# A change to a kernel

A Trainium2 kernel in raw Bass for eight cores. Each change is traced through the code before it is run; then its result is given, and at the end why.

## The inputs

From the reference program:

~~~python
kernel_name = 'mk_xattn_seq_d2_seqx_r8_94ce6d'
~~~

The reference program's inputs, by name, type and shape, before any split over the cores:

~~~text
x: float32 [4, 256, 256]
ctx_2048: float32 [4, 256, 256]
mask_BxS2_bf1: bool [4, 256]
L0_xattn_Wq: float32 [256, 256]
L0_xattn_Wk: float32 [256, 256]
L0_xattn_Wv: float32 [256, 256]
L0_xattn_Wo: float32 [256, 256]
L0_xattn_ln_gamma: float32 [256]
L0_xattn_ln_beta: float32 [256]
L0_xattn_gate: float32 [1]
L1_xattn_ln1_scale: float32 [256]
L1_xattn_ln1_offset: float32 [256]
L1_xattn_wq1: float32 [256, 2048]
L1_xattn_bq1: float32 [2048]
L1_xattn_wk1: float32 [256, 2048]
L1_xattn_bk1: float32 [2048]
L1_xattn_wv1: float32 [256, 2048]
L1_xattn_bv1: float32 [2048]
L1_xattn_wo1: float32 [2048, 256]
L1_xattn_bo1: float32 [256]
L1_xattn_bias_k1: float32 [1, 1, 16, 128]
L1_xattn_bias_v1: float32 [1, 1, 16, 128]
L1_xattn_ln2_scale: float32 [256]
L1_xattn_ln2_offset: float32 [256]
L1_xattn_wq2: float32 [256, 2048]
L1_xattn_bq2: float32 [2048]
L1_xattn_wk2: float32 [256, 2048]
L1_xattn_bk2: float32 [2048]
L1_xattn_wv2: float32 [256, 2048]
L1_xattn_bv2: float32 [2048]
L1_xattn_wo2: float32 [2048, 256]
L1_xattn_bo2: float32 [256]
L1_xattn_bias_k2: float32 [1, 1, 16, 128]
L1_xattn_bias_v2: float32 [1, 1, 16, 128]
L1_xattn_ln_mlp_scale: float32 [256]
L1_xattn_ln_mlp_offset: float32 [256]
L1_xattn_w_fc1: float32 [256, 1024]
L1_xattn_b_fc1: float32 [1024]
L1_xattn_w_fc2: float32 [1024, 256]
L1_xattn_b_fc2: float32 [256]
~~~

## The kernel

This version passes the check below. Parts that the changes do not touch are left out, as marked.

~~~python
from contextlib import ExitStack
import numpy as np
import concourse.bass as bass
from concourse import mybir
from concourse.alu_op_type import AluOpType as ALU
ACT = mybir.ActivationFunctionType
F32 = mybir.dt.float32
F32R = mybir.dt.float32r
U8 = mybir.dt.uint8
AX_X = mybir.AxisListType.X
P = 128
CORES = 8
BATCH, SEQ, HID = 4, 256, 256
QH = BATCH * SEQ // CORES // P
assert QH == 1
KT = HID // P
TT = SEQ // P
HEADS = 16
EPS = 1e-5
HD0 = HID // HEADS
SLOT0 = 32
HT0 = P // HD0
# ... lines 23 to 26 left out
LAYERS = 2
HD = 128
SCALE = float(HD) ** -0.5
QUAD = 4
QW = QUAD * HD
QUADS = LAYERS * HEADS // QUAD
LQ = HEADS // QUAD
PAIRS = LAYERS * HEADS // 2
LP = HEADS // 2
TOK = SEQ + 1
KW = SEQ + 2
FF = 1024
FT = FF // P
WARM_UP = 10
VSLOTS = 4
PT_SLOTS = 4
WSLOTS = 2
W2_AT, W2_PARTS = 10, 4
C_LN = 0
NORMS = 4
C_GATE = C_LN + NORMS * 2 * KT
C_B1 = C_GATE + 1
C_OWN = C_B1 + FT
C_BQ = C_OWN + G0_PAIR
C_BK = C_BQ + LAYERS * HEADS
C_BIASK = C_BK + LAYERS * HEADS
C_BIASV = C_BIASK + LAYERS * HEADS
C_END = C_BIASV + LAYERS * HEADS
G0 = HEADS // 2
V, K, Q, A = "V", "K", "Q", "A"
GATED_FILL = {1: [(V, 0, 0)], 2: [(V, 0, 1)], 3: [(K, 0)], 4: [(K, 1)], 5: [(V, 1, 0)], 6: [(V, 1, 1)], 7: [(K, 2)],
              8: [(K, 3)], 9: [(V, 2, 0)]}
END_FILL = [
# ... lines 60 to 63 left out
STEP_FILL = {
# ... lines 65 to 67 left out
BETA_AT = {2: -8, 3: -5, 4: 0, 5: 1, 6: 7, 7: 9}
GATED_AT = -(G0 + 3)
ACT_HI = {-12: [(V, 0, 0), (V, 0, 1)], -11: [(K, 0, 0)], -10: [(K, 0, 1)], -9: [(V, 1, 0)], -8: [(V, 1, 1)],
# ... lines 71 to 75 left out
POOL_LO = {-12: [(V, 0, 1)], -11: [(K, 0, 0)], -10: [(K, 0, 1)], -9: [(V, 1, 0)],
# ... lines 77 to 95 left out
RING = projection_order()
RING_AT = {item: i for i, item in enumerate(RING)}
RING_BANKS = 3
def build_program(nc, x_rows, x_t, ctx_rows, ctx_t, mask_rows, cols, ident_in, w0q, w0k, w0v, w0o,
                  wv, wk, wq, wo, bv_rows, out_rows, w1, w2, out):
    with ExitStack() as ctx:
        def sb(name, shape, dt=F32, on=ctx):
            return on.enter_context(nc.sbuf_tensor(name, shape, dt))
        def sem(name):
            return ctx.enter_context(nc.semaphore(name))
        sc = ctx.enter_context(nc.psum_tensor("sc", [P, 2, 512], F32))
        pt_ps = ctx.enter_context(nc.psum_tensor("pt_ps", [P, 512], F32))
        a_ps = ctx.enter_context(nc.psum_tensor("a_ps", [P, 512], F32))
        o_ps = ctx.enter_context(nc.psum_tensor("o_ps", [P, 512], F32))
        ring = [ctx.enter_context(nc.psum_tensor(f"ring{i}", [P, 512], F32)) for i in range(RING_BANKS)]
        def ring_bank(item):
            return ring[RING_AT[item] % RING_BANKS]
        prm = sb("prm", [P, C_END])
        ident = sb("ident", [P, P])
        x = sb("x", [P, HID])
        xb = sb("xb", [P, HID])
        xn = sb("xn", [P, HID])
        zero, eps = sb("zero", [P, P]), sb("eps", [P, 1])
        hT = sb("hT", [P, KT, P])
        rows_b = sb("rows_b", [P, LAYERS + 1, HID])
        ln_st, ln_mv = sb("ln_st", [P, TT, 6]), sb("ln_mv", [P, TT, 2])
        ln_sd, ln_rstd = sb("ln_sd", [P, TT]), sb("ln_rstd", [P, TT])
        ct_raw = sb("ct_raw", [P, KT, SEQ])
        ctxH, ctxL = sb("ctxH", [P, KT, SEQ], F32R), sb("ctxL", [P, KT, SEQ], F32R)
        unread = sb("unread", [P, 2 * NORMS])
        told = sb("told", [P, 2])
        nb, sm, rs = sb("nb", [P, 2, 2]), sb("sm", [P, 2, 2]), sb("rs", [P, 2, 2])
        pr = sb("pr", [P, 2, 2, KW])
        pt = sb("pt", [P, PT_SLOTS, 512])
        wv_raw, wk_raw, wq_raw = [sb(n, [P, 2, KT * QW]) for n in ("wv_raw", "wk_raw", "wq_raw")]
        wo_raw = sb("wo_raw", [P, QUAD * HID])
        wvH, wvL = sb("wvH", [P, WSLOTS, KT, QW], F32R), sb("wvL", [P, WSLOTS, KT, QW], F32R)
        wkH, wkL = sb("wkH", [P, WSLOTS, KT, QW], F32R), sb("wkL", [P, WSLOTS, KT, QW], F32R)
        woH, woL = sb("woH", [P, 2, QUAD, HID], F32R), sb("woL", [P, 2, QUAD, HID], F32R)
        bv_s, beta_s = sb("bv_s", [QUADS, 2, QW]), sb("beta_s", [QUADS, QW])
        beta = sb("beta", [P, 2, QW])
        beta_rows = nc.dram_tensor("beta_rows", (QUADS, QW), F32).ap()
        kb_d = sb("kb_d", [P, LAYERS * HEADS])
        kb_s = sb("kb_s", [P, LAYERS * HEADS])
        kbH, kbL = sb("kbH", [P, LAYERS * HEADS], F32R), sb("kbL", [P, LAYERS * HEADS], F32R)
        qH, qL = sb("qH", [P, 2, 2, P], F32R), sb("qL", [P, 2, 2, P], F32R)
        kH, kL = sb("kH", [P, VSLOTS, QUAD, KW], F32R), sb("kL", [P, VSLOTS, QUAD, KW], F32R)
        v = sb("v", [P, VSLOTS, TT, QW])
        a_last = sb("a_last", [P, 2, P])
# ... lines 145 to 160 left out
        w1_s = sb("w1_s", [P, KT, FF])
        w2_s, w2H, w2L = sb("w2_s", [P, FT, HID]), sb("w2H", [P, FT, HID], F32R), sb("w2L", [P, FT, HID], F32R)
        gel = wq_raw[:, 0].rearrange("p (f q) -> p f q", q=P)
        gelH, gelL = [t[:, 0].rearrange("p k (f q) -> p (k f) q", q=P) for t in (wvH, wvL)]
        res = sb("res", [P, HID])
        d_crows = [sem(f"d_crows{t}") for t in range(TT)]
        d_xt, d_w0q, d_prm, d_ident, d_w0k, d_w0v, d_w0o = [
            sem("d_" + n) for n in ("xt", "w0q", "prm", "ident", "w0k", "w0v", "w0o")]
        d_ct, d_mask, d_x, d_rows, d_w1, d_w2, d_out = [
            sem("d_" + n) for n in ("ct", "mask", "x", "rows", "w1", "w2", "out")]
        d_wv, d_wk, d_wq, d_beta = [[sem(f"d_{n}{i}") for i in range(2)] for n in ("wv", "wk", "wq", "beta")]
        d_bv, d_rows_out = sem("d_bv"), sem("d_rows_out")
        d_wo = [sem(f"d_wo{h}") for h in range(2)]
        c_hi, c_lo = sem("c_hi"), sem("c_lo")
        wv_hi, wv_lo, wk_hi, wk_lo = [
            [sem(f"{n}{i}") for i in range(WSLOTS)] for n in ("wv_hi", "wv_lo", "wk_hi", "wk_lo")]
        wo_hi, wo_lo = sem("wo_hi"), sem("wo_lo")
        beta_done, kb_diff, kb_scaled, kb_hi, kb_lo, kb_in = [
            sem(n) for n in ("beta_done", "kb_diff", "kb_scaled", "kb_hi", "kb_lo", "kb_in")]
        ln_stat, ln_agg, ln_dev, ln_rs, ln_xn, ln_tr, ln_aff = [
            sem(n) for n in ("ln_stat", "ln_agg", "ln_dev", "ln_rs", "ln_xn", "ln_tr", "ln_aff")]
        consts = sem("consts")
        q0_mm, q0m_hi, q0m_lo, k0_mm, k0_hi, k0_lo, v0_mm, v0_zero, v0_cp = [
            sem(n) for n in ("q0_mm", "q0m_hi", "q0m_lo", "k0_mm", "k0_hi", "k0_lo",
                             "v0_mm", "v0_zero", "v0_cp")]
        mask_s, mask_ready, gate_t, a0_cp, o0_mm = [
            sem(n) for n in ("mask_s", "mask_ready", "gate_t", "a0_cp", "o0_mm")]
        s_mm, s_max, s_exp, s_rs, s_norm, t_mm, pt_cp, pv_mm = [
            sem(n) for n in ("s_mm", "s_max", "s_exp", "s_rs", "s_norm", "t_mm", "pt_cp", "pv_mm")]
        a_hi, a_lo, o_mm, x_add, xb_add = [sem(n) for n in ("a_hi", "a_lo", "o_mm", "x_add", "xb_add")]
        q_mm, q_hi, q_lo, k_mm, k_hi, k_lo, v_mm, v_add = [
            sem(n) for n in ("q_mm", "q_hi", "q_lo", "k_mm", "k_hi", "k_lo", "v_mm", "v_add")]
        f1_mm, f1_gelu, w2_hi, w2_lo, gel_hi, gel_lo, f2_mm, f2_add = [
            sem(n) for n in ("f1_mm", "f1_gelu", "w2_hi", "w2_lo", "gel_hi", "gel_lo", "f2_mm", "f2_add")]
        as_f32 = lambda ap: ap.bitcast(F32)
        def w2_part(tile, i):
            f = FT // W2_PARTS
            return tile[:, i * f:(i + 1) * f, :]
        def context_bank(kt):
            return (ring_bank("LN0"), pt_ps)[kt]
        def gated_head(k, h):
            return k // 2 * HG0 + k % 2 + 2 * h
        def three_passes(pe, dst, lhs, rhs, first, last):
            pe.matmul(dst, lhs[0], rhs[0], start=first, stop=False)
            pe.matmul(dst, lhs[0], rhs[1], start=False, stop=False)
            return pe.matmul(dst, lhs[1], rhs[0], start=False, stop=last)
# ... lines 207 to 220 left out
        def split_count(n, halves):
            return n // WSLOTS * 2 + halves
        def heads_bank(p, h):
            hh = h if p == PAIRS - 1 else p % 2 * 2 + h
            return (ring_bank((A, p)) if p == PAIRS - 1 else a_ps)[:, hh * P:(hh + 1) * P]
        def half(ap, h):
            return ap[:, h * 512:(h + 1) * 512]
        def flat(ap):
            return ap.rearrange("p a b -> p (a b)")
        block = ctx.enter_context(nc.Block())
        @block.sync
        def _(sp):
            def load_wv(n):
                if n >= 2:
                    sp.wait_ge(wv_hi[(n - 2) % WSLOTS], split_count(n - 2, 2))
                    sp.wait_ge(wv_lo[(n - 2) % WSLOTS], split_count(n - 2, 2))
                sp.dma_start(wv_raw[:, n % 2, :], wv[n]).then_inc(d_wv[n % 2], 16)
            def load_wk(n):
                if n >= 2:
                    sp.wait_ge(wk_hi[(n - 2) % WSLOTS], split_count(n - 2, 2))
                    sp.wait_ge(wk_lo[(n - 2) % WSLOTS], split_count(n - 2, 2))
                sp.dma_start(wk_raw[:, n % 2, :], wk[n]).then_inc(d_wk[n % 2], 16)
            def load_beta(n):
                if n >= 2:
                    sp.wait_ge(v_add, TT * (n - 2) + TT)
                if n == 0:
                    sp.wait_ge(d_rows_out, 16)
                src = beta_rows[n]
                sp.dma_start(beta[:, n % 2, :], bass.AP(tensor=src.tensor, offset=src.offset,
                                                        ap=[[0, P], [1, QW]])).then_inc(d_beta[n % 2], 16)
            def load_wq(n):
                if n >= 2:
                    sp.wait_ge(q_mm, 2 * (n - 2) + 2)
                sp.dma_start(wq_raw[:, n % 2, :], wq[n]).then_inc(d_wq[n % 2], 16)
            def load_wo(n, h):
                if n >= 1:
                    sp.wait_ge(wo_hi, 2 * n + h - 1)
                    sp.wait_ge(wo_lo, 2 * n + h - 1)
                sp.dma_start(half(wo_raw, h), half(wo[n], h)).then_inc(d_wo[h], 16)
            def load_w1():
                sp.wait_ge(x_add, 1)
                sp.dma_start(flat(w1_s[:, :, :]), w1).then_inc(d_w1, 16)
            def load_w2():
                sp.wait_ge(x_add, 1)
                sp.dma_start(flat(w2_s[:, :, :]), w2).then_inc(d_w2, 16)
            for t in range(TT):
                sp.dma_start(c_rows[:, t, :], ctx_rows[:, t * HID:(t + 1) * HID]).then_inc(d_crows[t], 16)
            sp.dma_start(ident[:, :], ident_in).then_inc(d_ident, 16)
            sp.dma_start(flat(bv_s[:, :, :]), bv_rows).then_inc(d_bv, 16)
            sp.dma_start(prm[:, :], cols).then_inc(d_prm, 16)
            sp.dma_start(flat(xt_raw[:, :, :]), x_t).then_inc(d_xt, 16)
            sp.dma_start(flat(w0q_s[:, :, :]), w0q).then_inc(d_w0q, 16)
            sp.dma_start(flat(w0k_s[:, :, :]), w0k).then_inc(d_w0k, 16)
            sp.dma_start(mask8[:, :], mask_rows).then_inc(d_mask, 16)
            sp.dma_start(flat(w0v_s[:, :, :]), w0v).then_inc(d_w0v, 16)
            sp.dma_start(flat(ct_raw[:, :, :]), ctx_t).then_inc(d_ct, 16)
            sp.wait_ge(beta_done, 1)
            sp.dma_start(beta_rows, beta_s[:, :]).then_inc(d_rows_out, 16)
            load_wv(0)
            load_wk(0)
            load_wv(1)
            load_beta(0)
            load_wk(1)
            load_beta(1)
            sp.dma_start(flat(w0o_s[:, :, :]), w0o).then_inc(d_w0o, 16)
            sp.dma_start(x[:, :], x_rows).then_inc(d_x, 16)
            sp.dma_start(flat(rows_b[:, :, :]), bass.AP(tensor=out_rows.tensor, offset=out_rows.offset,
                                                        ap=[[0, P], [1, (LAYERS + 1) * HID]])).then_inc(d_rows, 16)
            done_at = {item[:2]: step for step in sorted(POOL_LO) for item in POOL_LO[step]}
            later = [(2 * (n - 1) + h, load_wo, n, h) for n in range(1, QUADS) for h in range(2)]
            for n in range(2, QUADS):
                later += [(done_at[V, n - 2], load_wv, n), (BETA_AT[n], load_beta, n),
                          (done_at[K, n - 2], load_wk, n), (2 * (n - 2) - 1, load_wq, n)]
            later += [(-8, load_wq, 0), (-6, load_wq, 1), (-5, load_wo, 0, 0), (-5, load_wo, 0, 1)]
            later += [(5, load_w2), (7, load_w1)]
            for step, load, *quad in sorted(later, key=lambda entry: entry[0]):
                load(*quad)
            sp.wait_ge(f2_add, 1)
            sp.dma_start(out, res[:, :]).then_inc(d_out, 16)
            sp.wait_ge(d_out, 16)
        @block.tensor
        def _(pe):
            def take_bank(item):
                i = RING_AT[item]
                if i >= RING_BANKS:
                    pe.wait_ge(*released(RING[i - RING_BANKS]))
                return ring_bank(item)
            def norm_transposes(i):
                pe.wait_ge(ln_xn, TT + i)
                for kt in range(KT):
                    mm = pe.transpose(pt_ps[:, kt * P:(kt + 1) * P], xn[:, kt * P:(kt + 1) * P], ident[:, :])
                mm.then_inc(ln_tr, 1)
            def project_v(n, tt):
                dst = take_bank((V, n, tt))
                pe.wait_ge(wv_lo[n % WSLOTS], split_count(n, 2))
                for kt in range(KT):
                    t = slice(tt * P, (tt + 1) * P)
                    w = n % WSLOTS
                    mm = three_passes(pe, dst[:, :], (ctxH[:, kt, t], ctxL[:, kt, t]),
                                      (wvH[:, w, kt, :], wvL[:, w, kt, :]), kt == 0, kt == KT - 1)
                mm.then_inc(v_mm, 1)
            def project_k(p):
                dst = take_bank((K, p))
                n = p // 2
                pe.wait_ge(wk_lo[n % WSLOTS], split_count(n, 2))
                for h in range(2):
                    for kt in range(KT):
                        c = (p % 2 * 2 + h) * HD
                        mm = three_passes(pe, dst[:, h * SEQ:(h + 1) * SEQ],
                                          (wkH[:, n % WSLOTS, kt, c:c + HD], wkL[:, n % WSLOTS, kt, c:c + HD]),
                                          (ctxH[:, kt, :], ctxL[:, kt, :]), kt == 0, kt == KT - 1)
                mm.then_inc(k_mm, 1)
            def project_q(p):
                dst = take_bank((Q, p))
                n = p // 2
                pe.wait_ge(d_wq[n % 2], 16 * (n // 2 + 1))
                pe.wait_ge(ln_aff, KT * (p // LP + 2))
                for h in range(2):
                    for kt in range(KT):
                        c = kt * QW + (p % 2 * 2 + h) * HD
                        mm = pe.matmul(dst[:, h * P:(h + 1) * P], wq_raw[:, n % 2, c:c + HD], hT[:, kt, :],
                                       start=kt == 0, stop=kt == KT - 1)
                mm.then_inc(q_mm, 1)
            def fill(items):
                for item in items:
                    if item[0] == V:
                        project_v(*item[1:])
                    else:
                        project_k(*item[1:])
            def keep_warm(products):
                for _ in range(products):
                    pe.matmul(sc[:, 0, 0:P], zero[:, :], zero[:, :], start=True, stop=True)
            pe.wait_ge(consts, 1)
            keep_warm(WARM_UP)
            pe.wait_ge(d_ident, 16)
            for tt in range(TT):
                pe.wait_ge(ln_xn, tt + 1)
                for kt in range(KT):
                    mm = pe.transpose(context_bank(kt)[:, tt * P:(tt + 1) * P], c_n[:, tt, kt * P:(kt + 1) * P],
                                      ident[:, :])
            mm.then_inc(ln_tr, 1)
            pe.wait_ge(d_xt, 16)
            pe.wait_ge(d_w0q, 16)
# ... lines 364 to 368 left out
            def gated_keys(t):
                if t == 0:
                    pe.wait_ge(d_w0k, 16)
                    pe.wait_ge(ln_aff, KT)
                else:
                    pe.wait_ge(k0_lo, t)
                for kt in range(KT):
                    mm = pe.matmul(ring_bank("K0")[:, t * SEQ:(t + 1) * SEQ], w0k_s[:, kt, t * P:(t + 1) * P],
                                   anT[:, kt, :], start=kt == 0, stop=kt == KT - 1)
                mm.then_inc(k0_mm, 1)
            def gated_rows():
                dst = a_ps
                pe.wait_ge(d_w0v, 16)
                for tt in range(TT):
                    for kt in range(KT):
                        mm = pe.matmul(dst[:, tt * HID:(tt + 1) * HID], anT[:, kt, tt * P:(tt + 1) * P],
                                       w0v_s[:, kt, :], start=kt == 0, stop=kt == KT - 1)
                mm.then_inc(v0_mm, 1)
            def transposes(s):
                pe.wait_ge(s_norm, s + 1)
                if s >= 1:
                    pe.wait_ge(pt_cp, s)
                for h in range(2):
                    for tt in range(TT):
                        c = (h * TT + tt) * P
                        mm = pe.transpose(pt_ps[:, c:c + P], pr[:, s % 2, h, tt * P:(tt + 1) * P], ident[:, :])
                mm.then_inc(t_mm, 1)
# ... lines 396 to 423 left out
            def gated_output(g):
                if g == 0:
                    pe.wait_ge(d_w0o, 16)
                pe.wait_ge(a0_cp, g + 1)
                mm = pe.matmul(o_ps[:, 0:HID], a0[:, g, :], w0o_s[:, g, :], start=g == 0, stop=g == NG0 - 1)
                if g == NG0 - 1:
                    mm.then_inc(o0_mm, 1)
# ... lines 431 to 462 left out
            def values(p):
                n = p // 2
                pe.wait_ge(pt_cp, G0 + p + 1)
                pe.wait_ge(v_add, TT * n + TT)
                if p == 0:
                    pe.wait_ge(a0_cp, NG0)
# ... lines 469 to 472 left out
                for h in range(2):
                    hh = p % 2 * 2 + h
                    for tt in range(TT):
                        mm = pe.matmul(heads_bank(p, h), v[:, n % VSLOTS, tt, hh * HD:(hh + 1) * HD],
                                       pt[:, (G0 + p) % PT_SLOTS, (h * TT + tt) * P:(h * TT + tt + 1) * P],
                                       start=tt == 0, stop=tt == TT - 1)
                mm.then_inc(pv_mm, 1)
            def output(p):
                n = p // 2
                if p == PAIRS - 1:
                    pe.wait_ge(a_hi, 2 * PAIRS)
                    pe.wait_ge(d_wo[1], 16 * QUADS)
                    for h in range(2):
                        mm = pe.matmul(o_ps[:, 0:HID], a_last[:, h, :], wo_raw[:, (2 + h) * HID:(3 + h) * HID],
                                       start=False, stop=h == 1)
                    mm.then_inc(o_mm, 1)
                    return
                pe.wait_ge(a_lo, 2 * p + 2)
                pe.wait_ge(wo_lo, 2 * n + 1 + p % 2)
                if p % LP == 0:
                    pe.wait_ge(x_add, p // LP + 1)
                for h in range(2):
                    hh = p % 2 * 2 + h
                    mm = three_passes(pe, o_ps[:, 0:HID], (aH[:, p % 2, h, :], aL[:, p % 2, h, :]),
                                      (woH[:, n % 2, hh, :], woL[:, n % 2, hh, :]),
                                      p % LP == 0 and h == 0, p % LP == LP - 1 and h == 1)
                mm.then_inc(o_mm, 1)
# ... lines 500 to 532 left out
            output(p - 3)
            pe.wait_ge(xb_add, LAYERS)
            pe.matmul(o_ps[:, 0:HID], ident[:, :], xb[:, :], start=False, stop=False)
            transposes(G0 + p)
            values(p - 1)
            output(p - 2)
            values(p)
            output(p - 1)
            output(p)
            keep_warm(9)
            norm_transposes(NORMS - 1)
            keep_warm(4)
            pe.wait_ge(d_w1, 16)
            for i in range(FT // 2):
                dst = take_bank(("F", i))
                for j in range(2):
                    f = 2 * i + j
                    for kt in range(KT):
                        if f == 0:
                            pe.wait_ge(ln_aff, KT * (NORMS - 1) + kt + 1)
                        mm = pe.matmul(dst[:, j * P:(j + 1) * P], w1_s[:, kt, f * P:(f + 1) * P], hT[:, kt, :],
                                       start=kt == 0, stop=kt == KT - 1)
                mm.then_inc(f1_mm, 1)
            pe.wait_ge(w2_lo, W2_PARTS)
            pe.wait_ge(xb_add, LAYERS + 1)
            for f in range(FT):
                pe.wait_ge(gel_lo, f // 2 + 1)
                mm = three_passes(pe, o_ps[:, 0:HID], (gelH[:, f, :], gelL[:, f, :]), (w2H[:, f, :], w2L[:, f, :]),
                                  f == 0, f == FT - 1)
            mm.then_inc(f2_mm, 1)
        @block.scalar
        def _(act):
            def norm_affine(i, kt, dst, src):
                act.wait_ge(ln_tr, i + 1)
                c = C_LN + i * 2 * KT + kt
                act.activation(dst, src, ACT.Identity, bias=prm[:, c + KT:c + KT + 1],
                               scale=prm[:, c:c + 1]).then_inc(ln_aff, 1)
            def gated_keys_hi(t):
                act.wait_ge(k0_mm, t + 1)
                act.activation(k0H[:, t, :], ring_bank("K0")[:, t * SEQ:(t + 1) * SEQ], ACT.Copy).then_inc(k0_hi, 1)
            def load_table(func, i):
                act.activation(unread[:, i:i + 1], eps[:, :], func)
            def norm_deviation(i):
                tiles = TT if i == 0 else 1
                act.wait_ge(ln_agg, TT + i)
                act.activation(ln_sd[:, 0:tiles], ln_mv[:, 0:tiles, 1], ACT.Sqrt,
                               bias=eps[:, :]).then_inc(ln_dev, 1)
            def splits_hi(step):
                for kind, n, h in ACT_HI.get(step, []):
                    raw, hi, loaded, done, used = {
                        V: (wv_raw, wvH, d_wv, wv_hi, v_mm), K: (wk_raw, wkH, d_wk, wk_hi, k_mm)}[kind]
                    act.wait_ge(loaded[n % 2], 16 * (n // 2 + 1))
                    if n >= WSLOTS:
                        act.wait_ge(used, 2 * (n - WSLOTS) + 2)
                    act.activation(half(flat(hi[:, n % WSLOTS]), h), half(raw[:, n % 2, :], h),
                                   ACT.Copy).then_inc(done[n % WSLOTS], 1)
            def exponentials(s, src, scale, width):
                act.wait_ge(s_max, s + 1)
                if s >= 2:
                    act.wait_ge(t_mm, s - 1)
                    act.wait_ge(s_rs, s - 1)
                for h in range(2):
                    e = act.activation(pr[:, s % 2, h, 0:width], src[:, h, 0:width], ACT.Exp,
                                       bias=nb[:, s % 2, h:h + 1], scale=scale, accum_out=sm[:, s % 2, h:h + 1])
                e.then_inc(s_exp, 1)
            def copy_transposed(s):
                act.wait_ge(t_mm, s + 1)
                if s >= PT_SLOTS:
                    act.wait_ge(pv_mm, s - PT_SLOTS + 1)
                act.activation(pt[:, s % PT_SLOTS, :], pt_ps[:, :], ACT.Copy).then_inc(pt_cp, 1)
            def key_hi(p):
                act.wait_ge(k_mm, p + 1)
                n = p // 2
                if n >= VSLOTS:
                    act.wait_ge(s_mm, G0 + 2 * (n - VSLOTS) + 2)
                act.activation(kH[:, n % VSLOTS, p % 2 * 2:p % 2 * 2 + 2, 0:SEQ],
                               ring_bank((K, p))[:, :].rearrange("p (h t) -> p h t", h=2),
                               ACT.Copy, scale=SCALE).then_inc(k_hi, 1)
            def query_hi(p):
                act.wait_ge(q_mm, p + 1)
                if p >= 2:
                    act.wait_ge(s_mm, G0 + p - 1)
                for h in range(2):
                    c = C_BQ + 2 * p + h
                    act.activation(qH[:, p % 2, h, :], ring_bank((Q, p))[:, h * P:(h + 1) * P], ACT.Identity,
                                   bias=prm[:, c:c + 1]).then_inc(q_hi, 1)
            def values_hi(p):
                act.wait_ge(pv_mm, G0 + p + 1)
                if p >= 2:
                    act.wait_ge(o_mm, p - 1)
                for h in range(2):
                    c = C_BIASV + 2 * p + h
                    dst = aH[:, p % 2, h, :] if p < PAIRS - 1 else a_last[:, h, :]
                    act.activation(dst, heads_bank(p, h), ACT.Identity, bias=prm[:, c:c + 1]).then_inc(a_hi, 1)
            def fill_hi(items):
                for item in items:
                    if item[0] == K:
                        key_hi(item[1])
            act.wait_ge(consts, 2)
            load_table(ACT.Sqrt, 0)
            norm_deviation(0)
            load_table(ACT.Exp, 1)
            act.wait_ge(d_prm, 16)
            act.activation(prm[:, C_GATE:C_GATE + 1], prm[:, C_GATE:C_GATE + 1], ACT.Tanh).then_inc(gate_t, 1)
            act.wait_ge(kb_scaled, 1)
            act.activation(kbH[:, :], kb_s[:, :], ACT.Copy).then_inc(kb_hi, 1)
# ... lines 639 to 644 left out
            for k in range(G0 + 3):
                if k >= 4 and k % 2 == 0:
                    g = (k - 4) // 2
                    act.wait_ge(pv_mm, k - 2)
                    act.activation(a0[:, g, :], a_ps[:, g * P:(g + 1) * P], ACT.Copy).then_inc(a0_cp, 1)
                if 2 <= k < G0 + 2:
                    copy_transposed(k - 2)
# ... lines 652 to 685 left out
            exponentials(G0 + p - 1, sc, 1.0, TOK)
            values_hi(p - 2)
            copy_transposed(G0 + p - 1)
            exponentials(G0 + p, sc, 1.0, TOK)
            copy_transposed(G0 + p)
            values_hi(p - 1)
            values_hi(p)
            load_table(ACT.Sqrt, 2 * NORMS - 2)
            norm_deviation(NORMS - 1)
            load_table(ACT.Gelu, 2 * NORMS - 1)
            for f in range(FT):
                act.wait_ge(f1_mm, f // 2 + 1)
                act.activation(gel[:, f, :], ring_bank(("F", f // 2))[:, f % 2 * P:(f % 2 + 1) * P], ACT.Gelu,
                               bias=prm[:, C_B1 + f:C_B1 + f + 1]).then_inc(f1_gelu, 1)
        @block.vector
        def _(dve):
            def norm(i, srcs, dsts, done):
                for t, src in enumerate(srcs):
                    if i == 0:
                        dve.wait_ge(d_crows[t], 16)
                    dve.bn_stats(ln_st[:, t, :], src).then_inc(ln_stat, 1)
                dve.wait_ge(ln_stat, done + len(srcs))
                for t in range(len(srcs)):
                    dve.bn_aggr(ln_mv[:, t, :], ln_st[:, t, :]).then_inc(ln_agg, 1)
                t = len(srcs)
                dve.wait_ge(ln_dev, i + 1)
                dve.reciprocal(ln_rstd[:, 0:t], ln_sd[:, 0:t]).then_inc(ln_rs, 1)
                dve.wait_ge(ln_rs, i + 1)
                for t, (src, dst) in enumerate(zip(srcs, dsts)):
                    dve.tensor_scalar(dst, src, ln_mv[:, t, 0:1], ln_rstd[:, t:t + 1],
                                      ALU.subtract, ALU.mult).then_inc(ln_xn, 1)
            def maxima(p):
                s = G0 + p
                dve.wait_ge(s_mm, s + 1)
                dve.wait_ge(s_exp, s - 1)
                dve.tensor_reduce(nb[:, s % 2, :], sc[:, :, 0:TOK], AX_X, ALU.max, negate=True).then_inc(s_max, 1)
            def normalise(s):
                dve.wait_ge(s_exp, s + 1)
                dve.reciprocal(rs[:, s % 2, :], sm[:, s % 2, :]).then_inc(s_rs, 1)
                dve.wait_ge(s_rs, s + 1)
                for h in range(2):
                    t = dve.tensor_scalar(pr[:, s % 2, h, 0:SEQ], pr[:, s % 2, h, 0:SEQ],
                                          rs[:, s % 2, h:h + 1], None, ALU.mult, ALU.add, accum_out=told[:, h:h + 1])
                t.then_inc(s_norm, 1)
            def value_add(n, tt):
                dve.wait_ge(v_mm, TT * n + tt + 1)
                dve.wait_ge(d_beta[n % 2], 16 * (n // 2 + 1))
                if n >= VSLOTS:
                    dve.wait_ge(pv_mm, G0 + 2 * (n - VSLOTS) + 2)
                dve.tensor_tensor(v[:, n % VSLOTS, tt, :], ring_bank((V, n, tt))[:, :], beta[:, n % 2, :],
                                  ALU.add).then_inc(v_add, 1)
            def key_lo(p):
                n = p // 2
                dve.wait_ge(k_hi, p + 1)
                hh = p % 2 * 2
                dve.scalar_tensor_tensor(kL[:, n % VSLOTS, hh:hh + 2, 0:SEQ],
                                         ring_bank((K, p))[:, :].rearrange("p (h t) -> p h t", h=2), SCALE,
                                         as_f32(kH[:, n % VSLOTS, hh:hh + 2, 0:SEQ]),
                                         ALU.mult, ALU.subtract).then_inc(k_lo, 1)
            def query_lo(p):
                dve.wait_ge(q_hi, 2 * p + 2)
                for h in range(2):
                    c = C_BQ + 2 * p + h
                    dve.scalar_tensor_tensor(qL[:, p % 2, h, :], ring_bank((Q, p))[:, h * P:(h + 1) * P],
                                             prm[:, c:c + 1], as_f32(qH[:, p % 2, h, :]),
                                             ALU.add, ALU.subtract).then_inc(q_lo, 1)
            def values_lo(p):
                dve.wait_ge(a_hi, 2 * p + 2)
                for h in range(2):
                    c, hh = C_BIASV + 2 * p + h, p % 2 * 2 + h
                    dve.scalar_tensor_tensor(aL[:, p % 2, h, :], a_ps[:, hh * P:(hh + 1) * P], prm[:, c:c + 1],
                                             as_f32(aH[:, p % 2, h, :]), ALU.add, ALU.subtract).then_inc(a_lo, 1)
            def split_wo_hi(n, h):
                dve.wait_ge(d_wo[h], 16 * (n + 1))
                if n >= 2:
                    dve.wait_ge(o_mm, 2 * (n - 2) + 2)
                dve.tensor_copy(half(flat(woH[:, n % 2]), h), half(wo_raw[:, :], h)).then_inc(wo_hi, 1)
            def fill_lo(items):
                for item in items:
                    if item[0] == V:
                        value_add(*item[1:])
                    else:
                        key_lo(item[1])
            def mask_queries():
                src = ring_bank("Q0")[:, 0:KT * P]
                for i in range(G0_PAIR):
                    dve.tensor_scalar(q0mH[:, i, :], src, prm[:, C_OWN + i:C_OWN + i + 1], None,
                                      ALU.mult).then_inc(q0m_hi, 1)
                for i in range(G0_PAIR):
                    dve.wait_ge(q0m_hi, i + 1)
                    dve.scalar_tensor_tensor(q0mL[:, i, :], src, prm[:, C_OWN + i:C_OWN + i + 1],
                                             as_f32(q0mH[:, i, :]), ALU.mult, ALU.subtract).then_inc(q0m_lo, 1)
            def gated_keys_lo(t):
                dve.wait_ge(k0_hi, t + 1)
                dve.tensor_tensor(k0L[:, t, :], ring_bank("K0")[:, t * SEQ:(t + 1) * SEQ], as_f32(k0H[:, t, :]),
                                  ALU.subtract).then_inc(k0_lo, 1)
            def gated_values_copy():
                dve.wait_ge(v0_zero, 1)
                dve.wait_ge(v0_mm, 1)
                dve.tensor_copy(v0p[:, :, :, 0:HD0].rearrange("p t h d -> p (t h) d"),
                                a_ps[:, :].rearrange("p (n d) -> p n d", d=HD0)).then_inc(v0_cp, 1)
            def gated_maxima(k):
                dve.wait_ge(s_mm, k + 1)
                if k >= 2:
                    dve.wait_ge(s_exp, k - 1)
                for h in range(2):
                    t = dve.tensor_tensor_reduce(
                        out=s0[:, k % 2, h, :], in0=sc[:, h, 0:SEQ], in1=maskb[:, :],
                        scale=-1.0, scalar=3.0e38, op0=ALU.add, op1=ALU.min, accum_out=nb[:, k % 2, h:h + 1])
                t.then_inc(s_max, 1)
            dve.memset(zero[:, :], 0.0).then_inc(consts, 1)
            dve.memset(eps[:, :], EPS).then_inc(consts, 1)
            norm(0, [c_rows[:, t, :] for t in range(TT)], [c_n[:, t, :] for t in range(TT)], 0)
            dve.wait_ge(d_prm, 16)
            dve.wait_ge(ln_tr, 1)
            dve.tensor_scalar(anT[:, 1, :], context_bank(1)[:, 0:SEQ], prm[:, C_LN + 1:C_LN + 2],
                              prm[:, C_LN + KT + 1:C_LN + KT + 2], ALU.mult, ALU.add).then_inc(ln_aff, 1)
            dve.wait_ge(q0_mm, 1)
            mask_queries()
# ... lines 805 to 807 left out
            dve.wait_ge(mask_s, 1)
            dve.tensor_scalar(maskb[:, :], maskb[:, :], 1.0, 3.0e38, ALU.subtract, ALU.mult).then_inc(mask_s, 1)
            dve.wait_ge(mask_s, 2)
            dve.tensor_scalar(maskb[:, :], maskb[:, :], 10.0, None, ALU.mult).then_inc(mask_ready, 1)
            dve.wait_ge(mask_ready, 1)
            gated_maxima(0)
            dve.wait_ge(wv_hi[0], 1)
            dve.tensor_tensor(half(flat(wvL[:, 0]), 0), half(wv_raw[:, 0, :], 0), as_f32(half(flat(wvH[:, 0]), 0)),
                              ALU.subtract).then_inc(wv_lo[0], 1)
            gated_values_copy()
            for k in range(G0):
# ... lines 819 to 830 left out
            for l in range(LAYERS):
                first, last = l * LP, (l + 1) * LP - 1
                if l == 0:
                    dve.wait_ge(o0_mm, 1)
                    dve.scalar_tensor_tensor(x[:, :], o_ps[:, 0:HID], prm[:, C_GATE:C_GATE + 1], x[:, :],
                                             ALU.mult, ALU.add).then_inc(x_add, 1)
                else:
                    dve.wait_ge(o_mm, l * LP)
                    dve.wait_ge(xb_add, l)
                    dve.tensor_tensor(x[:, :], o_ps[:, 0:HID], xb[:, :], ALU.add).then_inc(x_add, 1)
                dve.wait_ge(x_add, l + 1)
                norm(l + 1, [x[:, :]], [xn[:, :]], TT + l)
# ... lines 843 to 869 left out
            split_wo_hi((p - 1) // 2, (p - 1) % 2)
            normalise(G0 + p - 1)
            maxima(p)
            fill_lo(STEP_FILL[p - 1])
            values_lo(p - 2)
            normalise(G0 + p)
            fill_lo(STEP_FILL[p])
            values_lo(p - 1)
            dve.wait_ge(o_mm, LAYERS * LP)
            norm(NORMS - 1, [o_ps[:, 0:HID]], [xn[:, :]], TT + LAYERS)
            dve.wait_ge(ln_tr, NORMS)
            c = C_LN + (NORMS - 1) * 2 * KT
            for kt in range(KT):
                dve.tensor_scalar(hT[:, kt, :], pt_ps[:, kt * P:(kt + 1) * P],
                                  prm[:, c + kt:c + kt + 1], prm[:, c + KT + kt:c + KT + kt + 1],
                                  ALU.mult, ALU.add).then_inc(ln_aff, 1)
            dve.tensor_tensor(xb[:, :], o_ps[:, 0:HID], rows_b[:, LAYERS, :], ALU.add).then_inc(xb_add, 1)
            for i in range(FT // 2):
                f = slice(2 * i, 2 * i + 2)
                dve.wait_ge(f1_gelu, 2 * i + 2)
                dve.tensor_copy(gelH[:, f, :], gel[:, f, :]).then_inc(gel_hi, 1)
                dve.wait_ge(gel_hi, i + 1)
                dve.tensor_tensor(gelL[:, f, :], gel[:, f, :], as_f32(gelH[:, f, :]), ALU.subtract).then_inc(gel_lo, 1)
            dve.wait_ge(xb_add, LAYERS + 1)
            dve.wait_ge(f2_mm, 1)
            dve.tensor_tensor(res[:, :], o_ps[:, 0:HID], xb[:, :], ALU.add).then_inc(f2_add, 1)
        @block.gpsimd
        def _(pool):
            def key_bias(n):
                if n >= VSLOTS:
                    pool.wait_ge(s_mm, G0 + 2 * (n - VSLOTS) + 2)
                for dst, src in ((kH, kbH), (kL, kbL)):
                    t = pool.tensor_scalar(dst[:, n % VSLOTS, :, SEQ:KW],
                                           as_f32(src[:, n * QUAD:(n + 1) * QUAD]).unsqueeze(2).to_broadcast(
                                               [P, QUAD, KW - SEQ]), 1.0, 1.0, ALU.mult, ALU.mult)
                t.then_inc(kb_in, 1)
            def splits_lo(step):
                for kind, n, h in POOL_LO.get(step, []):
                    raw, hi, lo, ready, done = {
                        V: (wv_raw, wvH, wvL, wv_hi, wv_lo), K: (wk_raw, wkH, wkL, wk_hi, wk_lo)}[kind]
                    pool.wait_ge(ready[n % WSLOTS], split_count(n, h + 1))
                    pool.tensor_tensor(half(flat(lo[:, n % WSLOTS]), h), half(raw[:, n % 2, :], h),
                                       as_f32(half(flat(hi[:, n % WSLOTS]), h)),
                                       ALU.subtract).then_inc(done[n % WSLOTS], 1)
            def split_wo_lo(n, h):
                pool.wait_ge(wo_hi, 2 * n + h + 1)
                if n >= 2:
                    pool.wait_ge(o_mm, 2 * (n - 2) + 2)
                pool.tensor_tensor(half(flat(woL[:, n % 2]), h), half(wo_raw[:, :], h),
                                   as_f32(half(flat(woH[:, n % 2]), h)), ALU.subtract).then_inc(wo_lo, 1)
            pool.memset(v0p[:, :, :, :], 0.0).then_inc(v0_zero, 1)
            pool.wait_ge(d_bv, 16)
            pool.tensor_tensor(beta_s[:, :], bv_s[:, 0, :], bv_s[:, 1, :], ALU.subtract).then_inc(beta_done, 1)
            pool.wait_ge(d_prm, 16)
            pool.tensor_tensor(kb_d[:, :], prm[:, C_BIASK:C_BIASK + LAYERS * HEADS],
                               prm[:, C_BK:C_BK + LAYERS * HEADS], ALU.subtract).then_inc(kb_diff, 1)
            pool.wait_ge(kb_diff, 1)
            pool.tensor_scalar(kb_s[:, :], kb_d[:, :], SCALE, 1.0, ALU.mult, ALU.mult).then_inc(kb_scaled, 1)
            pool.wait_ge(kb_hi, 1)
            pool.tensor_tensor(kbL[:, :], kb_s[:, :], as_f32(kbH[:, :]), ALU.subtract).then_inc(kb_lo, 1)
            pool.wait_ge(c_hi, KT)
            pool.tensor_tensor(ctxL[:, :, :], ct_raw[:, :, :], as_f32(ctxH[:, :, :]), ALU.subtract).then_inc(c_lo, 1)
            splits_lo(GATED_AT - 1)
            for k in range(-GATED_AT):
                splits_lo(GATED_AT + k)
                if k == 2:
                    pool.wait_ge(kb_lo, 1)
                    for n in range(VSLOTS):
                        key_bias(n)
            pool.wait_ge(d_rows, 16)
            for l in range(LAYERS):
                for p in range(l * LP, (l + 1) * LP):
                    if p < PAIRS - 1:
                        split_wo_lo(p // 2, p % 2)
                    if p % LP == 0:
                        pool.wait_ge(x_add, l + 1)
                        pool.tensor_tensor(xb[:, :], x[:, :], rows_b[:, l, :], ALU.add).then_inc(xb_add, 1)
                    splits_lo(p)
                    if W2_AT <= p < W2_AT + W2_PARTS:
                        i = p - W2_AT
                        pool.wait_ge(w2_hi, i + 1)
                        pool.tensor_tensor(w2_part(w2L, i), w2_part(w2_s, i), as_f32(w2_part(w2H, i)),
                                           ALU.subtract).then_inc(w2_lo, 1)
                    if p % 2 == 1 and VSLOTS <= p // 2 + VSLOTS < QUADS:
                        key_bias(p // 2 + VSLOTS)
def _by_partition(a):
    n = a.shape[0] // P
    return a.reshape(n, P, a.shape[1]).transpose(1, 0, 2).reshape(P, -1)
# ... lines 958 to 975 left out
    def quads(name):
        w = np.stack(layer(name)).reshape(LAYERS, KT, P, LQ, QW)
        return w.transpose(0, 3, 2, 1, 4).reshape(QUADS, P, KT * QW)
    wo = np.stack(layer("wo")).reshape(LAYERS, LQ, QUAD, HD, HID).transpose(0, 1, 3, 2, 4).reshape(QUADS, P, -1)
# ... lines 980 to 998 left out
def kernel(**inputs):
    import concourse.bacc as bacc
    from concourse.bass_utils import run_bass_kernel_spmd
    nc = bacc.Bacc("TRN2", target_bir_lowering=False, num_devices=CORES)
    maps = _layout(inputs)
    args = {name: nc.dram_tensor(name, a.shape, mybir.dt.from_np(a.dtype), kind="ExternalInput").ap()
            for name, a in maps[0].items()}
    out = nc.dram_tensor("out", (P, HID), F32, kind="ExternalOutput").ap()
    build_program(nc, **args, out=out)
    r = run_bass_kernel_spmd(nc, maps, core_ids=list(range(CORES)))
    return np.stack([r.results[c]["out"] for c in range(CORES)]).reshape(BATCH, SEQ, HID)
~~~

## The check

Each version is built for the chip and then run in the instruction-level simulator with its race detector on. The run must end, and the outputs must be finite and agree with the reference within bounds. A version can fail by a data race, a semaphore race, a deadlock, NaN or inf, wrong values, a read of memory that it has not written, or a refusal by the build. The simulator fills memory that was never written with NaN and refuses most reads of bytes that still belong to an earlier tile. The race detector takes semaphore waits and drains, with what follows from them, as order. Queue order serves between TensorE's matmuls and transposes, except in the row-tile case below; on another engine it does not order a compute instruction's write after an earlier compute instruction's read, whatever the distance. It also counts as data races, when nothing orders them, two engines on one PSUM bank and 32-partition quadrant, reads included; two matmuls from different row tiles of one tiling mode into one bank and quadrant; and two Pool instructions in which different Q7 cores both read or both write the same 16 partitions, the cores being counted from each operand's start partition. A wait on an engine's compute instruction covers its earlier compute instructions. Most reads of SBUF or PSUM bytes last written under another tensor's name are refused, padding included.

## Change 1, to the kernel above

~~~diff
--- before.py
+++ after.py
@@ -128,7 +128,7 @@
         pr = sb("pr", [P, 2, 2, KW])
         pt = sb("pt", [P, PT_SLOTS, 512])
         wv_raw, wk_raw, wq_raw = [sb(n, [P, 2, KT * QW]) for n in ("wv_raw", "wk_raw", "wq_raw")]
-        wo_raw = sb("wo_raw", [P, QUAD * HID])
+        wo_raw = sb("wo_raw", [P, 2, QUAD * HID])
         wvH, wvL = sb("wvH", [P, WSLOTS, KT, QW], F32R), sb("wvL", [P, WSLOTS, KT, QW], F32R)
         wkH, wkL = sb("wkH", [P, WSLOTS, KT, QW], F32R), sb("wkL", [P, WSLOTS, KT, QW], F32R)
         woH, woL = sb("woH", [P, 2, QUAD, HID], F32R), sb("woL", [P, 2, QUAD, HID], F32R)
@@ -170,7 +170,7 @@
             sem("d_" + n) for n in ("ct", "mask", "x", "rows", "w1", "w2", "out")]
         d_wv, d_wk, d_wq, d_beta = [[sem(f"d_{n}{i}") for i in range(2)] for n in ("wv", "wk", "wq", "beta")]
         d_bv, d_rows_out = sem("d_bv"), sem("d_rows_out")
-        d_wo = [sem(f"d_wo{h}") for h in range(2)]
+        d_wo = [[sem(f"d_wo{i}{h}") for h in range(2)] for i in range(2)]
         c_hi, c_lo = sem("c_hi"), sem("c_lo")
         wv_hi, wv_lo, wk_hi, wk_lo = [
             [sem(f"{n}{i}") for i in range(WSLOTS)] for n in ("wv_hi", "wv_lo", "wk_hi", "wk_lo")]
@@ -179,7 +179,7 @@
             sem(n) for n in ("beta_done", "kb_diff", "kb_scaled", "kb_hi", "kb_lo", "kb_in")]
         ln_stat, ln_agg, ln_dev, ln_rs, ln_xn, ln_tr, ln_aff = [
             sem(n) for n in ("ln_stat", "ln_agg", "ln_dev", "ln_rs", "ln_xn", "ln_tr", "ln_aff")]
-        consts = sem("consts")
+        consts, last_aff = sem("consts"), sem("last_aff")
         q0_mm, q0m_hi, q0m_lo, k0_mm, k0_hi, k0_lo, v0_mm, v0_zero, v0_cp = [
             sem(n) for n in ("q0_mm", "q0m_hi", "q0m_lo", "k0_mm", "k0_hi", "k0_lo",
                              "v0_mm", "v0_zero", "v0_cp")]
@@ -253,10 +253,10 @@
                     sp.wait_ge(q_mm, 2 * (n - 2) + 2)
                 sp.dma_start(wq_raw[:, n % 2, :], wq[n]).then_inc(d_wq[n % 2], 16)
             def load_wo(n, h):
-                if n >= 1:
-                    sp.wait_ge(wo_hi, 2 * n + h - 1)
-                    sp.wait_ge(wo_lo, 2 * n + h - 1)
-                sp.dma_start(half(wo_raw, h), half(wo[n], h)).then_inc(d_wo[h], 16)
+                if n >= 2:
+                    sp.wait_ge(wo_hi, 2 * (n - 2) + h + 1)
+                    sp.wait_ge(wo_lo, 2 * (n - 2) + h + 1)
+                sp.dma_start(half(wo_raw[:, n % 2], h), half(wo[n], h)).then_inc(d_wo[n % 2][h], 16)
             def load_w1():
                 sp.wait_ge(x_add, 1)
                 sp.dma_start(flat(w1_s[:, :, :]), w1).then_inc(d_w1, 16)
@@ -287,7 +287,7 @@
             sp.dma_start(flat(rows_b[:, :, :]), bass.AP(tensor=out_rows.tensor, offset=out_rows.offset,
                                                         ap=[[0, P], [1, (LAYERS + 1) * HID]])).then_inc(d_rows, 16)
             done_at = {item[:2]: step for step in sorted(POOL_LO) for item in POOL_LO[step]}
-            later = [(2 * (n - 1) + h, load_wo, n, h) for n in range(1, QUADS) for h in range(2)]
+            later = [(max(2 * (n - 2) + h, n + h - 2), load_wo, n, h) for n in range(1, QUADS) for h in range(2)]
             for n in range(2, QUADS):
                 later += [(done_at[V, n - 2], load_wv, n), (BETA_AT[n], load_beta, n),
                           (done_at[K, n - 2], load_wk, n), (2 * (n - 2) - 1, load_wq, n)]
@@ -310,6 +310,11 @@
                 for kt in range(KT):
                     mm = pe.transpose(pt_ps[:, kt * P:(kt + 1) * P], xn[:, kt * P:(kt + 1) * P], ident[:, :])
                 mm.then_inc(ln_tr, 1)
+            def last_transposes():
+                for kt in range(KT):
+                    pe.wait_ge(ln_xn, TT + NORMS - 1 + kt)
+                    pe.transpose(pt_ps[:, kt * P:(kt + 1) * P], xn[:, kt * P:(kt + 1) * P],
+                                 ident[:, :]).then_inc(ln_tr, 1)
             def project_v(n, tt):
                 dst = take_bank((V, n, tt))
                 pe.wait_ge(wv_lo[n % WSLOTS], split_count(n, 2))
@@ -481,9 +486,9 @@
                 n = p // 2
                 if p == PAIRS - 1:
                     pe.wait_ge(a_hi, 2 * PAIRS)
-                    pe.wait_ge(d_wo[1], 16 * QUADS)
+                    pe.wait_ge(d_wo[n % 2][1], 16 * (n // 2 + 1))
                     for h in range(2):
-                        mm = pe.matmul(o_ps[:, 0:HID], a_last[:, h, :], wo_raw[:, (2 + h) * HID:(3 + h) * HID],
+                        mm = pe.matmul(o_ps[:, 0:HID], a_last[:, h, :], wo_raw[:, n % 2, (2 + h) * HID:(3 + h) * HID],
                                        start=False, stop=h == 1)
                     mm.then_inc(o_mm, 1)
                     return
@@ -540,19 +545,23 @@
             output(p - 1)
             output(p)
             keep_warm(9)
-            norm_transposes(NORMS - 1)
-            keep_warm(4)
+            last_transposes()
+            keep_warm(2)
             pe.wait_ge(d_w1, 16)
-            for i in range(FT // 2):
-                dst = take_bank(("F", i))
-                for j in range(2):
-                    f = 2 * i + j
-                    for kt in range(KT):
-                        if f == 0:
-                            pe.wait_ge(ln_aff, KT * (NORMS - 1) + kt + 1)
-                        mm = pe.matmul(dst[:, j * P:(j + 1) * P], w1_s[:, kt, f * P:(f + 1) * P], hT[:, kt, :],
-                                       start=kt == 0, stop=kt == KT - 1)
-                mm.then_inc(f1_mm, 1)
+            first_two = [(0, 0), (2, 0), (0, 1), (2, 1)]
+            for f, kt in first_two + [(f, kt) for f in (1, 3, 4, 5, 6, 7) for kt in range(KT)]:
+                i, j = f // 2, f % 2
+                if j == 0 and kt == 0:
+                    take_bank(("F", i))
+                if f == 0:
+                    if kt == 0:
+                        pe.wait_ge(ln_aff, KT * (NORMS - 1) + 1)
+                    else:
+                        pe.wait_ge(last_aff, 1)
+                mm = pe.matmul(ring_bank(("F", i))[:, j * P:(j + 1) * P], w1_s[:, kt, f * P:(f + 1) * P], hT[:, kt, :],
+                               start=kt == 0, stop=kt == KT - 1)
+                if j == 1 and kt == KT - 1:
+                    mm.then_inc(f1_mm, 1)
             pe.wait_ge(w2_lo, W2_PARTS)
             pe.wait_ge(xb_add, LAYERS + 1)
             for f in range(FT):
@@ -692,6 +701,7 @@
             values_hi(p)
             load_table(ACT.Sqrt, 2 * NORMS - 2)
             norm_deviation(NORMS - 1)
+            norm_affine(NORMS - 1, 0, hT[:, 0, :], pt_ps[:, 0:P])
             load_table(ACT.Gelu, 2 * NORMS - 1)
             for f in range(FT):
                 act.wait_ge(f1_mm, f // 2 + 1)
@@ -699,7 +709,7 @@
                                bias=prm[:, C_B1 + f:C_B1 + f + 1]).then_inc(f1_gelu, 1)
         @block.vector
         def _(dve):
-            def norm(i, srcs, dsts, done):
+            def norm(i, srcs, dsts, done, parts=1):
                 for t, src in enumerate(srcs):
                     if i == 0:
                         dve.wait_ge(d_crows[t], 16)
@@ -711,9 +721,11 @@
                 dve.wait_ge(ln_dev, i + 1)
                 dve.reciprocal(ln_rstd[:, 0:t], ln_sd[:, 0:t]).then_inc(ln_rs, 1)
                 dve.wait_ge(ln_rs, i + 1)
+                w = HID // parts
                 for t, (src, dst) in enumerate(zip(srcs, dsts)):
-                    dve.tensor_scalar(dst, src, ln_mv[:, t, 0:1], ln_rstd[:, t:t + 1],
-                                      ALU.subtract, ALU.mult).then_inc(ln_xn, 1)
+                    for c in range(parts):
+                        dve.tensor_scalar(dst[:, c * w:(c + 1) * w], src[:, c * w:(c + 1) * w], ln_mv[:, t, 0:1],
+                                          ln_rstd[:, t:t + 1], ALU.subtract, ALU.mult).then_inc(ln_xn, 1)
             def maxima(p):
                 s = G0 + p
                 dve.wait_ge(s_mm, s + 1)
@@ -756,10 +768,10 @@
                     dve.scalar_tensor_tensor(aL[:, p % 2, h, :], a_ps[:, hh * P:(hh + 1) * P], prm[:, c:c + 1],
                                              as_f32(aH[:, p % 2, h, :]), ALU.add, ALU.subtract).then_inc(a_lo, 1)
             def split_wo_hi(n, h):
-                dve.wait_ge(d_wo[h], 16 * (n + 1))
+                dve.wait_ge(d_wo[n % 2][h], 16 * (n // 2 + 1))
                 if n >= 2:
                     dve.wait_ge(o_mm, 2 * (n - 2) + 2)
-                dve.tensor_copy(half(flat(woH[:, n % 2]), h), half(wo_raw[:, :], h)).then_inc(wo_hi, 1)
+                dve.tensor_copy(half(flat(woH[:, n % 2]), h), half(wo_raw[:, n % 2], h)).then_inc(wo_hi, 1)
             def fill_lo(items):
                 for item in items:
                     if item[0] == V:
@@ -876,13 +888,11 @@
             fill_lo(STEP_FILL[p])
             values_lo(p - 1)
             dve.wait_ge(o_mm, LAYERS * LP)
-            norm(NORMS - 1, [o_ps[:, 0:HID]], [xn[:, :]], TT + LAYERS)
-            dve.wait_ge(ln_tr, NORMS)
-            c = C_LN + (NORMS - 1) * 2 * KT
-            for kt in range(KT):
-                dve.tensor_scalar(hT[:, kt, :], pt_ps[:, kt * P:(kt + 1) * P],
-                                  prm[:, c + kt:c + kt + 1], prm[:, c + KT + kt:c + KT + kt + 1],
-                                  ALU.mult, ALU.add).then_inc(ln_aff, 1)
+            norm(NORMS - 1, [o_ps[:, 0:HID]], [xn[:, :]], TT + LAYERS, KT)
+            dve.wait_ge(ln_tr, NORMS + 1)
+            c = C_LN + (NORMS - 1) * 2 * KT + 1
+            dve.tensor_scalar(hT[:, 1, :], pt_ps[:, P:2 * P], prm[:, c:c + 1], prm[:, c + KT:c + KT + 1],
+                              ALU.mult, ALU.add).then_inc(last_aff, 1)
             dve.tensor_tensor(xb[:, :], o_ps[:, 0:HID], rows_b[:, LAYERS, :], ALU.add).then_inc(xb_add, 1)
             for i in range(FT // 2):
                 f = slice(2 * i, 2 * i + 2)
@@ -915,7 +925,7 @@
                 pool.wait_ge(wo_hi, 2 * n + h + 1)
                 if n >= 2:
                     pool.wait_ge(o_mm, 2 * (n - 2) + 2)
-                pool.tensor_tensor(half(flat(woL[:, n % 2]), h), half(wo_raw[:, :], h),
+                pool.tensor_tensor(half(flat(woL[:, n % 2]), h), half(wo_raw[:, n % 2], h),
                                    as_f32(half(flat(woH[:, n % 2]), h)), ALU.subtract).then_inc(wo_lo, 1)
             pool.memset(v0p[:, :, :, :], 0.0).then_inc(v0_zero, 1)
             pool.wait_ge(d_bv, 16)
~~~

### Trace

1. Hunks in order.
 - `wo_raw` becomes `[P, 2, QUAD*HID]`, 4096 bytes more per partition.
 - `d_wo` becomes two slots by two halves. `last_aff` is new.
 - `load_wo` waits two quads back and writes slot `n % 2`. Its entries in `later` move earlier.
 - `last_transposes` on PE: two transposes into `pt_ps`, each with its own `ln_xn` wait and `ln_tr` increment.
 - The last `output` reads `wo_raw[:, n % 2, ...]`.
 - PE tail: `keep_warm(2)`, and the F matmuls reordered by `first_two` with an `ln_aff` wait and a `last_aff` wait.
 - ACT gains `norm_affine(NORMS - 1, 0, hT[:, 0, :], pt_ps[:, 0:P])`.
 - DVE `norm` gains `parts`. `split_wo_hi` reads by slot. The last affine is kt=1 only, after `ln_tr` NORMS+1, and increments `last_aff`.
 - Pool `split_wo_lo` reads by slot.

2. Space and semaphores. The SBUF growth is 4 KiB per partition; tiles in lines 145 to 160 are left out, so a total cannot be formed. Three semaphores are added: `d_wo` goes from 2 to 4, plus `last_aff`. The printed declarations stay well below 256.

3. Does a `wo_raw` slot get overwritten while still read? Quad 2, half 0 goes to slot 0 and waits `wo_hi >= 1` and `wo_lo >= 1`, which are the splits of quad 0 half 0, the only readers of those bytes. Middle, n=4, h=1: waits 6 and 6; split (2,1) is number 2*2+1+1 = 6. Last, n=7, h=1: waits 12, and split (5,1) is number 12. Both readers have finished in each case, so the overwrite is ordered.

4. Do the `d_wo` counts match? Slot 0 gets quads 0, 2, 4, 6 and slot 1 gets 1, 3, 5, 7. `16 * (n // 2 + 1)` gives 16 for n=0 and n=1, 48 for n=4, 64 for n=7. Two DMAs never share one of these semaphores in flight: load n+2 waits on `wo_hi` of n, which itself waited on that load. The last `output` (p=15, n=7) waits `d_wo[1][1] >= 64` and reads slot 1 columns 512 to 1023, which is half 1. No later load touches slot 1.

5. Can the moved loads block the SP queue? n=1 falls at steps -1 and 0 without a wait. n=2 falls at 0 and 1, waiting for splits 0 and 1. n=7 falls at 10 and 11, waiting for splits 10 and 11 (counts 11, 12). Formerly a load at step 2(n-1)+h waited for count 2n+h-1, which is the split of the same step number. The relation of step to awaited split is the same, and each split needs only loads issued earlier. Some of the DVE middle loop is left out, but the printed relation shows no cycle.

6. Counts in the last norm. `ln_xn`: norm 0 gives 2, norms 1 and 2 give 4, and the two parts give 5 and 6. `last_transposes` waits `TT + NORMS - 1 + kt` = 5, then 6. `ln_tr`: the context transposes give 1, norms 1 and 2 give 2 and 3, then transpose kt=0 gives 4 and kt=1 gives 5. The slices in `norm` are 0:128 and 128:256 of `o_ps` and `xn`. `ln_stat`, `ln_agg`, `ln_dev` and `ln_rs` are unchanged. Is the `ln_aff` wait right? Three norms give 6, ACT gives 7, and PE waits for 3*2+1 = 7. Only ACT adds the seventh, while kt=1 goes to `last_aff`, so no mixed increments meet that wait.

7. Is `hT` free when ACT writes it? Its earlier readers are the `project_q` matmuls, which precede transpose kt=0 on PE. ACT waits `ln_tr >= 4`, which covers them. `prm` was loaded long before.

8. The new ACT read of `pt_ps`. `norm_affine` does `act.wait_ge(ln_tr, i + 1)`, with i=3, so 4. This is met by transpose kt=0 alone. ACT then reads `pt_ps[:, 0:P]`. What may PE do meanwhile? Next on PE are `pe.wait_ge(ln_xn, 6)` and the transpose into `pt_ps[:, P:2P]`. `pt_ps` is `[P, 512]` F32, one 2 KiB bank, so both touch the same bank in all four quadrants at different columns. Is the second transpose ordered after the ACT read? Its only wait is `ln_xn >= 6`, from DVE's second `tensor_scalar`. That instruction follows `ln_rs`, and `ln_rs` depends on ACT only through `ln_dev`, which is incremented by `norm_deviation` before the affine. Nothing from ACT's affine reaches it. Is the ACT read ordered after the second transpose? That would need `ln_tr >= 5`, and the wait is 4. Neither direction is ordered. The PSUM page of the Trainium skill says a TensorE write and a ScalarE read on one bank and quadrant collide whatever the columns, and asks for guarding by bank × quadrant rather than by address.

9. Second pair on the same bank. DVE waits `ln_tr >= NORMS + 1` = 5 and reads `pt_ps[:, P:2*P]`. It has no wait on `ln_aff` there. ACT's read of `pt_ps[:, 0:P]` waits only for 4, so ACT and DVE may read one bank together. The check counts reads by two engines as a conflict. This pair is unordered as well.

10. Did the previous code have either pair? `norm_transposes` incremented `ln_tr` once, after both transposes, and DVE alone read both halves. The new split creates both pairs.

11. The F matmuls. Order: (0,0), (2,0), (0,1), (2,1), then f=1, 3, 4 to 7. f=0 is in bank F0 and f=2 in bank F1, so the interleaved groups lie in different banks and the start flag of one does not clear the other. f=1 starts in F0's bank after f=0 has closed, and finished data stays. `f1_mm` rises after f=1, 3, 5, 7, giving 1 to 4, matching ACT's `f // 2 + 1`. The kt=1 products of f=2 follow the `last_aff` wait in PE order. `released` is left out, but F3 is taken after F0 was signalled, so no self-wait is visible.

12. Tail on DVE. `xb` is read by the PE identity matmul before the final `o_mm`, and DVE has waited for `o_mm`, so its write is ordered. `o_ps` is read by DVE only, and PE rewrites it after `xb_add >= 3`. This part is sound.

13. Weighing. The `wo_raw` double buffer, the counts and the matmul reorder hold. The faults are the unordered accesses to the `pt_ps` bank: PE's second transpose against ACT's affine read comes first, then ACT's read against DVE's read. Waits are satisfiable, so no deadlock comes first, and the columns are disjoint, so values need not go wrong in the simulator. The forecast is a data race by PSUM bank conflict.

Verdict before the run: it fails with a data race (chance of passing: 4 in 100).

### Result

The version failed with a data race.

~~~text
PsumBankConflict: PSUM bank conflict (core 0): Activation READ(pt_ps) and the earlier PE WRITE(pt_ps) both use PSUM bank 2, partitions 0-31, and nothing orders them: the earlier instruction is PE instruction #826 and engine Activation is only synchronized with PE instructions through #825.
Prior Instruction I-1361 :  PE Matmult wait:S[ln_xn]>=6 out=[dt.float32@pt_ps_set+128:[[512, 128], [1, 128]]] in=[dt.float32@ident_set:[[128, 128], [1, 128]], dt.float32@xn_set+128:[[256, 128], [1, 128]]] start_tensor_calc=True stop_tensor_calc=True is_transpose=True tile_size=(128, 128) tile_position=(0, 0)  update:S[ln_tr]++1
Current Instruction I-1905 : ACT Activation wait:S[ln_tr]>=4 out=[dt.float32@hT_set:[[256, 128], [1, 128]]] in=[dt.float32@pt_ps_set:[[512, 128], [1, 128]], dt.float32@prm_set+14:[[155, 128], [1, 1]], dt.float32@prm_set+12:[[155, 128], [1, 1]], 0] func=ActivationFunctionType.Identity  update:S[ln_aff]++1
~~~

## Trying a fix

Step 8 found it: I-1361, PE #826, is the kt=1 transpose; I-1905, the ACT affine at `ln_tr` 4, covers only #825. Step 9's DVE read shares the bank. A second bank cures both: `sc[:, 1]` is idle, and `keep_warm` writes only `sc[:, 0]`.

~~~diff
--- before.py
+++ after.py
@@ -314,5 +314,5 @@
                 for kt in range(KT):
                     pe.wait_ge(ln_xn, TT + NORMS - 1 + kt)
-                    pe.transpose(pt_ps[:, kt * P:(kt + 1) * P], xn[:, kt * P:(kt + 1) * P],
+                    pe.transpose((pt_ps[:, 0:P], sc[:, 1, 0:P])[kt], xn[:, kt * P:(kt + 1) * P],
                                  ident[:, :]).then_inc(ln_tr, 1)
             def project_v(n, tt):
@@ -892,5 +892,5 @@
             dve.wait_ge(ln_tr, NORMS + 1)
             c = C_LN + (NORMS - 1) * 2 * KT + 1
-            dve.tensor_scalar(hT[:, 1, :], pt_ps[:, P:2 * P], prm[:, c:c + 1], prm[:, c + KT:c + KT + 1],
+            dve.tensor_scalar(hT[:, 1, :], sc[:, 1, 0:P], prm[:, c:c + 1], prm[:, c + KT:c + KT + 1],
                               ALU.mult, ALU.add).then_inc(last_aff, 1)
             dve.tensor_tensor(xb[:, :], o_ps[:, 0:HID], rows_b[:, LAYERS, :], ALU.add).then_inc(xb_add, 1)
~~~

ACT now has the `pt_ps` bank to itself after `ln_tr` 4, and DVE reads `sc[:, 1]` after `ln_tr` 5. The last softmax reads of `sc` precede PE's transposes through `s_exp` and `s_norm`, so the new write is ordered. No count or space changes. The risk is a second fault, in the moved `wo_raw` loads or the reordered F products, whose counts hold; left-out lines keep some doubt. Chance of passing: 90 in 100.

The patched version passed the check.

The run confirms that the patch cures the fault: the second transpose and DVE's affine read now share a bank that ACT no longer reads, and no wait was added, so the split and its overlap stay. Nothing of the change is given up. The moved `wo_raw` loads and the reordered F products passed only together with the rest, so no run tested them alone, and the patched version was not run on a chip.

## Why change 1 failed

The deciding rule is that two engines on one PSUM bank and 32-partition quadrant need an order, whatever columns they touch, and two reads count as well. The check states it, and the PSUM page of the Trainium skill gives it too. Before the change, the single `ln_tr` increment came after both transposes.

A chip would be harmed if the two overlap: by the skill page a TensorE write against a ScalarE read raises `PSUM_COLLISION`, and the read mostly returns wrong data. Not run on a chip.

The trace in hindsight. The forecast was right, and steps 8 and 10 decided it. The second fault, in step 9, ACT against DVE reading one bank, is not named by the message; the patched version lacks it, since DVE reads `sc[:, 1, 0:P]` there. Step 5 rests partly on the left-out DVE loop and step 11 on the left-out `released`. The patched version keeps the `wo_raw` slots, the moved loads and the matmul reorder, so the simulator accepts them.

To carry over. When one increment after several PSUM writes is split into one per write, and another engine starts reading after the first, check whether a later write or another engine's read uses the same bank and quadrant with nothing to order it against that reader; separate columns do not help.
